# A change to a kernel

A Trainium2 kernel in raw Bass. Each change is traced through the code before it is run; then its result is given, and at the end why.

## The inputs

From the reference program:

~~~python
kernel_name = 'mk_xattn_seq_d1_seqx_r2_f32fa6'
~~~

The reference program's inputs, by name, type and shape:

~~~text
x: float32 [2, 2048, 640]
ctx_768: float32 [2, 128, 384]
L0_xattn_Wq: float32 [640, 640]
L0_xattn_Wk: float32 [384, 640]
L0_xattn_Wv: float32 [384, 640]
L0_xattn_Wq_ca: float32 [4, 640]
L0_xattn_Wk_ca: float32 [384, 640]
L0_xattn_Wv_ca: float32 [384, 640]
L0_xattn_Wout: float32 [640, 640]
L0_xattn_b_out: float32 [640]
~~~

## The kernel

This version passes the check below. Parts that the changes do not touch are left out, as marked.

~~~python
import numpy as np
import concourse.bass as bass
from concourse import mybir
from contextlib import ExitStack
F32, F32R = mybir.dt.float32, mybir.dt.float32r
ALU, ACT, AX = mybir.AluOpType, mybir.ActivationFunctionType, mybir.AxisListType
P = 128
B, S, H = 2, 2048, 640
NH, D = 8, 80
CAD = 384
NT = 4
NK = P - NT
SCALE = float(D) ** -0.5
TILES = S // P
KT = H // P
CT = CAD // P
SETS, R = 2, 4
# ... lines 18 to 20 left out
HALF = H // 2
CHUNKS = TILES // 2
ES = 2 * R
# ... lines 24 to 33 stand in the diff
    return [(i, c) for i in range(TILES)
# ... lines 35 to 40 stand in the diff
            return ctx.enter_context(nc.sbuf_tensor(name, shape, dt))
        def sem(name):
            return ctx.enter_context(nc.semaphore(name))
        ident = sb("ident", [P, P])
        one = sb("one", [P, 1])
# ... lines 46 to 53 stand in the diff
        xin = sb("xin", [P, 2, H])
        xb = sb("xb", [P, 4, R, D + 1])
# ... lines 56 to 62 left out
        with nc.sbuf_tensor("gk", [P, 4, P], F32R) as gk:
            pass
        p2x = sb("p2x", [P, TILES, NH, NT])
        with nc.sbuf_tensor("s2", [P, CT * NH, NT], F32) as s2, nc.sbuf_tensor("e2", [P, CT * NH, NT], F32) as e2:
# ... lines 67 to 73 stand in the diff
        r2 = sb("r2", [P, CT * NH])
        p2 = sb("p2", [P, CT, NH * NT])
        with nc.sbuf_tensor("ex", [P, TILES, NH, NK], F32) as ex:
# ... lines 77 to 106 stand in the diff
        def scores_of(u):
            return PS[:, 4 + 2 * u:6 + 2 * u, :]
# ... lines 109 to 111 left out
        def e_half(half):
            return half[:, 0:ES * CAD].rearrange("p (r n) -> p r n", r=ES)
        def xb_half(half):
# ... lines 115 to 122 stand in the diff
            return raws[:, :, n, half * R // 2:(half + 1) * R // 2, :]
        def nsum_of(h):
# ... lines 125 to 134 stand in the diff
        ctx_in_s, wkv_in_s, wq_in_s, wout_in_s = sem("ctx_loaded"), [sem("wk_loaded"), sem("wv_loaded")], [sem("wq_loaded0"), sem("wq_loaded1")], sem("wout_loaded")
        caT_made = sem("caT_made")
        ctxT_ps, ctxT_made, as_hi, as_made = sem("ctxT_ps"), sem("ctxT_made"), sem("as_hi"), sem("as_made")
        wqT_ps, wqT_made = sem("wqT_ps"), sem("wqT_made")
        kv_ps, kv_made = sem("kv_ps"), sem("kv_made")
        raw_ps, raw_made_a, raw_made_d = sem("raw_ps"), sem("raw_made_a"), sem("raw_made_d")
        mmh_made, mml_made, mmg_hi, mmg_made, wk2_made = sem("mmh_made"), sem("mml_made"), sem("mmg_hi"), sem("mmg_made"), sem("wk2_made")
        x_in = [sem("x_in0"), sem("x_in1")]
        xT_ps, xTh_made, xTl_made = sem("xT_ps"), sem("xTh_made"), sem("xTl_made")
# ... lines 144 to 150 stand in the diff
        xh_made, xl_made, ehi_made, elo_made, elo3_made = (sem("xh_made"), sem("xl_made"), sem("ehi_made"), sem("elo_made"),
                                                           sem("elo3_made"))
        rows_zero, aTs_zero = sem("rows_zero"), sem("aTs_zero")
        kept, reload_in, aTm_zero, aTm_ps, aTm_made = (sem("kept"), sem("reload_in"), sem("aTm_zero"), sem("aTm_ps"),
# ... lines 155 to 157 left out
        gk_made, sT_ps, e_made, pv_done, eh3_made = sem("gk_made"), sem("sT_ps"), sem("e_made"), sem("pv_done"), sem("eh3_made")
# ... lines 159 to 161 left out
        probs_made, pT_ps, pTh_made, pTl_made = sem("probs_made"), sem("pT_ps"), sem("pTh_made"), sem("pTl_made")
        out_ps, res_made = sem("out_ps"), sem("res_made")
        stored = [sem("stored0"), sem("stored1")]
        block = ctx.enter_context(nc.Block())
        x_rows = x.rearrange("b s n -> (b s) n")
        out_rows = out.rearrange("b s n -> (b s) n")
        @block.sync
        def _(sp):
            sp.dma_start(wqca_in[:, :], wqca).then_inc(stored[0], 16)
            for f in range(2):
                sp.dma_start(wq_in[:, :, f * HALF:(f + 1) * HALF], wq[:, f * HALF:(f + 1) * HALF].rearrange("(j p) n -> p j n", p=P))\
                    .then_inc(wq_in_s[f], 16)
# ... lines 174 to 184 stand in the diff
            load_x(0, 1, 1)
            for j in range(KT):
# ... lines 187 to 194 stand in the diff
                    for u in range(2):
                        sp.wait_ge(xT_ps, i + (b * TILES + u - 1))
                        load_x(b, i + u, u)
                for s in range(SETS):
# ... lines 199 to 205 left out
                    with sp.Fori(1, TILES // 4) as nkt:
                        kt = nkt * 4
                        for k in range(4):
                            sp.wait_ge(xl_made, kt + (b * 2 * TILES + s * TILES + k - 3))
                            load_xb(kt + k, k)
# ... lines 211 to 219 stand in the diff
                def store_and_load(steps):
                    with steps as ni:
# ... lines 222 to 232 left out
                for u in range(2):
                    store(TILES - 2 + u, u)
# ... lines 235 to 241 stand in the diff
            nc.gpsimd.memset(one[:, :], 1.0).then_inc(ident0, 1)
            nc.gpsimd.memset(ident[:, :], 0.0).then_inc(ident0, 1)
# ... lines 244 to 247 left out
            nc.gpsimd.affine_select(out=headmask[:, :, :], in_=headmask[:, :, :], compare_op=ALU.is_ge, fill=0.0, base=0,
                                    pattern=[[P, KT], [-D, NH]], channel_multiplier=1).then_inc(ident0, 1)
# ... lines 250 to 258 stand in the diff
                base = (CAD - 1) * P * i - (S - 1) * P * c
# ... lines 260 to 262 left out
            for n, (i, c) in enumerate(pairs):
                base = (CAD - 1) * P * i - (S - 1) * P * c
# ... lines 265 to 270 stand in the diff
                                            one[:, 0:1].broadcast_to([P, P]), ALU.mult).then_inc(gk_made, 1)
# ... lines 272 to 295 left out
                for s in range(SETS):
# ... lines 297 to 310 left out
                    with pool.Fori(1, TILES // 4 - 1) as nkt:
                        kt = nkt * 4
                        for k in range(4):
# ... lines 314 to 319 stand in the diff
                    nc.gpsimd.tensor_tensor(probs[:, u, :, 0:NK], ex[:, bass.ds(i, 1)].rearrange("p a h k -> p (a h) k"),
                                            rinv[:, bass.ds(i, 1), :].rearrange("p a h -> p (a h)").unsqueeze(2)
# ... lines 322 to 334 left out
        def _(act):
# ... lines 336 to 342 left out
            with act.Fori(0, B) as b:
# ... lines 344 to 357 left out
                def soft(i, u):
                    act.wait_ge(negmax_made, b * TILES + i + 1)
                    for h in range(NH):
                        last = nc.scalar.activation(
                            ex[:, bass.ds(i, 1), h, :].rearrange("p a k -> p (a k)"),
                            scores_of(u)[:, h // R, (h % R) * NK:(h % R + 1) * NK], ACT.Exp,
                            bias=negmax[:, u, h:h + 1], scale=SCALE, accum_out=sums[:, u, h:h + 1])
                    last.then_inc(exp_made, 1)
# ... lines 366 to 386 left out
                with act.Fori(1, TILES // 2 - 1) as ni:
                    i = ni * 2
                    for u in range(2):
                        xT(i + (u + 2), u)
                        soft(i + u, u)
# ... lines 392 to 402 stand in the diff
                    act.wait_ge(xb_in[k], b * 128 + (kt - k) * 4 + 16)
                    nc.scalar.activation(xb_half(mm_hi)[:, k, :], xb[:, k].rearrange("p r d -> p (r d)"), ACT.Copy)\
# ... lines 405 to 414 left out
                def key_exps(kt, k, next_x=True, sums_of=None):
                    for r in range(R):
# ... lines 417 to 420 left out
                        if sums_of is not None and r == (2, 0)[k]:
# ... lines 422 to 429 stand in the diff
                        key_exps(at + k, k, sums_of=(0 if s and k < 2 else None))
# ... lines 431 to 438 left out
                def hT(c):
# ... lines 440 to 483 stand in the diff
            nc.vector.memset(gs[:, :, :, 16:18], 1.0).then_inc(gs_set, 1)
# ... lines 485 to 496 stand in the diff
            with dve.Fori(0, B) as b:
# ... lines 498 to 502 left out
                def mm_low(n):
                    dve.wait_ge(mmh_made, b * KT * SETS + n + 1)
                    nc.vector.tensor_tensor(mm(mm_lo)[:, n // 2, n % 2, 0:SW].rearrange("p (r k) -> p r k", r=R), raw[:, n, :, 0:NK],
                                            mm(mm_hi)[:, n // 2, n % 2, 0:SW].bitcast(F32).rearrange("p (r k) -> p r k", r=R),
                                            ALU.subtract).then_inc(mml_made, 1)
                def gs_half(u, s, lo):
# ... lines 509 to 523 stand in the diff
                        nc.vector.tensor_copy(gs_half(u, s, 0).bitcast(F32R), g_rep(u, s)).then_inc(gs_hi, 1)
                    dve.wait_ge(gs_hi, b * 2 * TILES + i * 2 + 2)
# ... lines 526 to 534 stand in the diff
                def inv(i, u):
                    dve.wait_ge(exp_made, b * TILES + i + 1)
                    nc.vector.reciprocal(rinv[:, bass.ds(i, 1), :].rearrange("p a h -> p (a h)"), sums[:, u, :]).then_inc(rinv_made, 1)
# ... lines 538 to 552 left out
                dve.wait_ge(caT_made, 1)
                dve.wait_ge(gs_set, 4)
# ... lines 555 to 561 stand in the diff
                dve.wait_ge(as_hi, (b + 1) * CT)
                for c in range(CT):
                    nc.vector.tensor_tensor(as_half(c, 1).bitcast(F32R), ca(c), as_half(c, 0), ALU.subtract).then_inc(as_made, 1)
# ... lines 565 to 576 left out
                        inv(i + (u - 1), u)
# ... lines 578 to 589 stand in the diff
                nc.vector.tensor_reduce(mraw[:, :, :].rearrange("p c h -> p (c h)"), mpart[:, :, :].rearrange("p k n -> p n k"),
# ... lines 591 to 630 left out
                def value_rows(c):
                    at = (0, 2, 0)[c]
                    ps = PS[:, at:at + 2, 0:R * (D + 1)].rearrange("p s (r d) -> p s r d", r=R)
                    dve.wait_ge(nT_ps, b * CT + c + 1)
                    nc.vector.reciprocal(rl[:, c, :].rearrange("p (s r) -> p s r", s=SETS), ps[:, :, :, D]).then_inc(rl_made, 1)
                    dve.wait_ge(rl_made, b * CT + c + 1)
                    for s in range(SETS):
# ... lines 638 to 649 stand in the diff
                dve.wait_ge(m2_made, b + 1)
                nc.vector.tensor_tensor(s2[:, :, :], sc2, m2[:, :].unsqueeze(2).broadcast_to([P, CT * NH, NT]), ALU.subtract).then_inc(s2_made, 1)
# ... lines 652 to 655 left out
# ... lines 656 to 688 stand in the diff
            pe.wait_ge(stored[0], 16)
            pe.wait_ge(ident_made, 1)
            for j in range(KT):
                last = nc.tensor.transpose(PS[:, 0, j * NT:(j + 1) * NT], wqca_in[:, j * P:(j + 1) * P], ident[0:NT, 0:NT])
            last.then_inc(wca_ps, 1)
            pe.wait_ge(wca_made, 1)
            for h in range(NH):
# ... lines 696 to 699 left out
                for j in range(KT):
                    last = nc.tensor.transpose(flat(2 * (h % 2))[0:D, j * P:(j + 1) * P], wq_in[:, j, h * D:(h + 1) * D], ident[:, :])
                last.then_inc(wqT_ps, 1)
            pe.wait_ge(ctx_in_s, 16)
            for c in range(CT):
                for b in range(B):
                    last = nc.tensor.transpose(flat(4)[:, (c * B + b) * P:(c * B + b + 1) * P], ctx_tok[:, b, c * P:(c + 1) * P],
# ... lines 707 to 727 stand in the diff
                for r in range(R):
                    h = (n % 2) * R + r
# ... lines 730 to 736 stand in the diff
                def xT(i, u, first=False):
                    pe.wait_ge(x_in[u], b * TILES * 16 + (i - u) * 8 + 16)
# ... lines 739 to 805 left out
                with pe.Fori(1, TILES // 2 - 1) as ni:
                    i = ni * 2 + 1
                    for u in range(2):
# ... lines 809 to 830 stand in the diff
                    for c in range(CT):
# ... lines 832 to 887 left out
                def values_T(c):
                    pe.wait_ge(hs1_made, b * CT + c + 1)
                    for j in range(KT):
# ... lines 891 to 911 stand in the diff
                    for j in range(KT):
# ... lines 913 to 925 stand in the diff
                for n, (i, c) in enumerate(pairs):
                    last = mul(PS[:, p2x_bank(i), i * 32:(i + 1) * 32], sel[:, n, :], p2[:, c, :],
                               start=(n == 0 or pairs[n - 1][0] != i), stop=(n + 1 == len(pairs) or pairs[n + 1][0] != i))
                    if n + 1 == len(pairs) or (i, pairs[n + 1][0]) == (1, 2):
# ... lines 930 to 961 stand in the diff
# ... lines 962 to 973 left out
~~~

## The check

Each version is built for the chip and then run in the instruction-level simulator with its race detector on. The run must end, and the outputs must be finite and agree with the reference within bounds. A version can fail by a data race, a semaphore race, a deadlock, NaN or inf, wrong values, a read of memory that it has not written, or a refusal by the build. The simulator fills memory that was never written with NaN and refuses most reads of bytes that still belong to an earlier tile.

## Change 1, to the kernel above

~~~diff
--- before.py
+++ after.py
@@ -24,10 +24,14 @@
 AHEAD = 6
 UNITS = CT * NH // 2
 HALVES = (range(UNITS // 2), range(UNITS // 2, UNITS))
-VW_ORDER = [14, 15] + list(range(14))
+GROUPS = TILES // 2
+G2 = 2 * P
 RAW_AT = 2 * -(-KT * SETS * R * P // (2 * NH * NK))
-RELOADS = 16 * (1 + KT)
+RELOADS = 16 * KT
 MXB = CHUNKS * UNITS
+def head_pieces():
+    return [[(h, max(h * D, j * P) - j * P, min((h + 1) * D, (j + 1) * P) - j * P) for h in range(NH)
+             if h * D < (j + 1) * P and (h + 1) * D > j * P] for j in range(KT)]
 def gather_pairs():
     index = np.linspace(0, CAD - 1, S).astype(np.int64)
     assert (index == (np.arange(S) * (CAD - 1)) // (S - 1)).all()
@@ -35,6 +39,9 @@
             for c in range(index[i * P] // P, index[i * P + P - 1] // P + 1)]
 def build(nc, x, ctx_in, wq, wk, wv, wqca, wkca, wvca, wout, bout, out):
     pairs = gather_pairs()
+    pieces = head_pieces()
+    first_piece = [sum(len(pieces[k]) for k in range(j)) for j in range(KT + 1)]
+    NP = first_piece[KT]
     ctx = ExitStack()
     with ctx:
         def sb(name, shape, dt=F32):
@@ -46,8 +53,12 @@
         headmask = sb("headmask", [P, KT, NH])
         wca = sb("wca", [P, KT, NH, NT])
         sel = sb("sel", [P, len(pairs), P])
-        vT = sb("vT", [P, NH, P])
-        wh = sb("wh", [P, NH, H])
+        with nc.sbuf_tensor("wh", [P, NH, H], F32) as wh:
+            pass
+        wo_hi = sb("wo_hi", [P, KT, H], F32R)
+        with nc.sbuf_tensor("wo_in", [P, KT, H], F32) as wo_in:
+            pass
+        wo_lo = sb("wo_lo", [P, KT, H], F32R)
         mm_hi = sb("mm_hi", [P, KT * SETS * BANK], F32R)
         mm_lo = sb("mm_lo", [P, KT * SETS * BANK], F32R)
         wk2 = sb("wk2", [P, KT, NH, NT])
@@ -67,7 +78,7 @@
             pass
         mpart = sb("mpart", [P, CHUNKS, CT * NH])
         mraw = sb("mraw", [P, CT, NH])
-        caT = sb("caT", [P, B, CT, NT])
+        caT = sb("caT", [P, CT, B, NT])
         rl = sb("rl", [P, CT, NH])
         m2 = sb("m2", [P, CT * NH])
         l2 = sb("l2", [P, CT * NH])
@@ -77,30 +88,33 @@
             pass
         with (nc.sbuf_tensor("wq_in", [P, KT, H], F32) as wq_in, nc.sbuf_tensor("wkv_in", [P, 4, CT, H], F32) as wkv_in,
               nc.sbuf_tensor("ctx_tok", [P, B, CAD], F32) as ctx_tok, nc.sbuf_tensor("ctxT", [P, CT, B, P], F32) as ctxT,
-              nc.sbuf_tensor("ones_row", [1, P], F32) as ones_row, nc.sbuf_tensor("wqca_in", [NT, H], F32) as wqca_in):
+              nc.sbuf_tensor("v_tok", [P, B, H], F32) as v_tok, nc.sbuf_tensor("v_ca", [B * NT, H], F32) as v_ca,
+              nc.sbuf_tensor("wqca_in", [NT, H], F32) as wqca_in):
             pass
         with nc.sbuf_tensor("raws", [P, B, KT * SETS, R, P], F32) as raws:
             raw, raw_next = raws[:, 0], raws[:, 1]
         reserve_ex = sb("reserve_ex", [P, TILES * NH * NK])
-        with nc.sbuf_tensor("hs1", [P, CT, NH, D], F32) as hs1:
+        with (nc.sbuf_tensor("res", [P, 2, H], F32) as res, nc.sbuf_tensor("v_in", [P, H], F32) as v_in,
+              nc.sbuf_tensor("bias", [P, H], F32) as bias):
             pass
         xT_hi = sb("xT_hi", [P, 2, KT, P], F32R)
         xT_lo = sb("xT_lo", [P, 2, KT, P], F32R)
-        with nc.sbuf_tensor("kT", [P, NH, B, P], F32) as kT, nc.sbuf_tensor("vT_next", [D, NH, P], F32) as vT_next:
+        with nc.sbuf_tensor("kT", [P, NH, B, P], F32) as kT:
             pass
         with nc.sbuf_tensor("gT", [P, SETS, S], F32R) as gT:
             with nc.sbuf_tensor("aTm", [P, R, CAD], F32R) as aTm:
                 pass
             with nc.sbuf_tensor("e", [P, ES, CAD], F32) as e:
                 pass
+            with nc.sbuf_tensor("hs1", [P, CT, NH, D], F32) as hs1:
+                pass
         with nc.sbuf_tensor("ns0", [D + 1, R, CAD], F32) as ns0, nc.sbuf_tensor("ns1", [D + 1, R, CAD], F32) as ns1:
             pass
         with nc.sbuf_tensor("hs1T", [P, CT, KT, P], F32) as hs1T:
             pass
         probs = sb("probs", [P, 2, NH, P])
-        pT_hi = sb("pT_hi", [P, 2, NH, P], F32R)
-        pT_lo = sb("pT_lo", [P, 2, NH, P], F32R)
-        res = sb("res", [P, 2, H])
+        pT_hi = sb("pT_hi", [P, NH, 2, P], F32R)
+        pT_lo = sb("pT_lo", [P, NH, 2, P], F32R)
         PS = ctx.enter_context(nc.psum_tensor("PS", [P, 8, BANK], F32))
         def flat(first, banks=2):
             return PS[:, first:first + banks, :].rearrange("p b n -> p (b n)")
@@ -115,8 +129,10 @@
             return half[:, ES * CAD:ES * CAD + 4 * R * (D + 1)].rearrange("p (k n) -> p k n", k=4)
         def mm(half):
             return half[:, :].rearrange("p (k s n) -> p k s n", k=KT, s=SETS)
-        def vw(half):
-            return half[:, :].rearrange("p (h f n) -> p h f n", h=NH, f=2)
+        def vp(half):
+            return half[:, 0:NP * P].rearrange("p (k n) -> p k n", k=NP)
+        def oT(half):
+            return half[:, NP * P:NP * P + KT * G2].rearrange("p (j n) -> p j n", j=KT)
         def raw_ps_of(n, half):
             return PS[:, 2 * (n % 4) + half, :].rearrange("p (r b k) -> p b r k", r=R // 2, b=B)
         def raw_to(n, half):
@@ -125,10 +141,8 @@
             return (ns0, ns1)[h // R][:, h % R, :]
         def p2x_bank(i):
             return 2 if i < 2 else 5
-        def vw_bank(n):
-            return (4 if VW_ORDER.index(n) < 2 else 6) + n % 2
         raw_kept = nc.dram_tensor("raw_kept", (P, KT * SETS, R, P), F32, kind="Internal").ap()
-        vT_kept = nc.dram_tensor("vT_kept", (D, NH, P), F32, kind="Internal").ap()
+        v_kept = nc.dram_tensor("v_kept", (B, P, H), F32, kind="Internal").ap()
         sel_made, mask_made, gs_set = sem("sel_made"), sem("mask_made"), sem("gs_set")
         ident0, ident_made = sem("ident0"), sem("ident_made")
         wca_ps, wca_made = sem("wca_ps"), sem("wca_made")
@@ -144,7 +158,10 @@
         sc_ps, top_made, negmax_made, exp_made = sem("sc_ps"), sem("top_made"), sem("negmax_made"), sem("exp_made")
         gs_hi, gs_made, gT_ps, gT_made = sem("gs_hi"), sem("gs_made"), sem("gT_ps"), sem("gT_made")
         rinv_made = sem("rinv_made")
-        vw_ps, vwh_made, vwl_made = sem("vw_ps"), sem("vwh_made"), sem("vwl_made")
+        v_ps, v_made, v_saved, v_loaded, bias_in = sem("v_ps"), sem("v_made"), sem("v_saved"), sem("v_loaded"), sem("bias_in")
+        wo_hi_made, wo_made, vp_zero, vph_made, vpl_made = (sem("wo_hi_made"), sem("wo_made"), sem("vp_zero"), sem("vph_made"),
+                                                            sem("vpl_made"))
+        oT_ps, oTh_made, oTl_made, xbias = sem("oT_ps"), sem("oTh_made"), sem("oTl_made"), sem("xbias")
         aT_ps, aT_made = sem("aT_ps"), sem("aT_made")
         mx_ps, mx_made, asm_hi, asm_made = sem("mx_ps"), sem("mx_made"), sem("asm_hi"), sem("asm_made")
         xb_in = [sem(f"xb_in{k}") for k in range(4)]
@@ -174,11 +191,6 @@
             sp.dma_start(ctx_tok[:, :, :], ctx_in.rearrange("b t n -> t b n")).then_inc(ctx_in_s, 16)
             for w, ready in ((wk, 0), (wkca, 1), (wv, 2), (wvca, 3)):
                 sp.dma_start(wkv_in[:, ready], w.rearrange("(c p) n -> p c n", p=P)).then_inc(wkv_in_s[ready // 2], 16)
-            sp.wait_ge(mask_made, 3)
-            sp.wait_ge(rows_zero, 3)
-            sp.dma_start(vT[D:D + 1, 0, :], ones_row[:, :]).then_inc(stored[1], 16)
-            sp.wait_ge(kv_made, 2 * NH)
-            sp.dma_start(vT_kept, vT_next[:, :, :]).then_inc(reload_in, 16)
             def load_x(b, i, u):
                 sp.dma_start(xin[:, u, :], x_rows[bass.ds(i * P + b * S, P), :]).then_inc(x_in[u], 16)
             load_x(0, 0, 0)
@@ -187,8 +199,11 @@
                 sp.wait_ge(raw_made_a, (j + 1) * SETS)
                 sp.wait_ge(raw_made_d, (j + 1) * SETS)
                 sp.dma_start(raw_kept[:, j * SETS:(j + 1) * SETS], raw_next[:, j * SETS:(j + 1) * SETS]).then_inc(kept, 16)
-            sp.dma_start(wh[0:D, :, :], wout.rearrange("(h d) n -> d h n", d=D)).then_inc(wout_in_s, 16)
-            sp.dma_start(wh[D:D + 1, 0, :], bout.rearrange("(a n) -> a n", a=1)).then_inc(wout_in_s, 16)
+            sp.dma_start(wo_in[:, :, :], wout.rearrange("(j p) n -> p j n", p=P)).then_inc(wout_in_s, 16)
+            sp.wait_ge(v_made, 3)
+            sp.dma_start(v_kept[:, 0:NK].rearrange("b k n -> k b n"), v_tok[0:NK, :, :]).then_inc(v_saved, 16)
+            for b in range(B):
+                sp.dma_start(v_kept[b, NK:P], v_ca[b * NT:(b + 1) * NT, :]).then_inc(v_saved, 16)
             for b in range(B):
                 with sp.Fori(1, TILES // 2) as ni:
                     i = ni * 2
@@ -211,9 +226,10 @@
                 sp.wait_ge(xT_ps, (b + 1) * TILES)
                 load_x(b, 0, 0)
                 load_x(b, 1, 1)
-                if b + 1 < B:
-                    sp.wait_ge(vw_ps, (b + 1) * 2 * NH)
-                    sp.dma_start(vT[0:D], vT_kept).then_inc(reload_in, 16)
+                sp.wait_ge(sc_ps, (b + 1) * TILES)
+                sp.wait_ge(v_saved, 48)
+                sp.dma_start(v_in[:, :], v_kept[b]).then_inc(v_loaded, 16)
+                sp.dma_start(bias[:, :], bout.partition_broadcast(P)).then_inc(bias_in, 16)
                 def store(i, u):
                     sp.wait_ge(res_made, i + (b * TILES + 2))
                     sp.dma_start(out_rows[bass.ds(i * P + b * S, P), :], res[:, u, :]).then_inc(stored[u], 16)
@@ -235,7 +251,7 @@
                     if b + 1 < B:
                         load_x(b + 1, u, u)
             for u in range(2):
-                sp.wait_ge(stored[u], 16 + B * TILES // 2 * 16)
+                sp.wait_ge(stored[u], (1 - u) * 16 + B * TILES // 2 * 16)
             sp.wait_ge(kept, KT * 16)
         @block.gpsimd
         def _(pool):
@@ -250,9 +266,6 @@
             pool.wait_ge(ident0, 4)
             nc.gpsimd.affine_select(out=headmask[:, :, :], in_=headmask[:, :, :], compare_op=ALU.is_gt, fill=0.0, base=D,
                                     pattern=[[-P, KT], [D, NH]], channel_multiplier=-1).then_inc(mask_made, 1)
-            nc.gpsimd.memset(ones_row[:, :], 1.0).then_inc(mask_made, 1)
-            pool.wait_ge(mask_made, 2)
-            nc.gpsimd.memset(ones_row[:, NK:P], 0.0).then_inc(mask_made, 1)
             nc.gpsimd.memset(sel[:, :, :], 1.0).then_inc(sel_made, 1)
             pool.wait_ge(sel_made, 1)
             for n, (i, c) in enumerate(pairs):
@@ -265,6 +278,12 @@
                 nc.gpsimd.affine_select(out=sel[:, n, :], in_=sel[:, n, :], compare_op=ALU.is_gt, fill=0.0,
                                         base=(S - 1) - base, pattern=[[-(CAD - 1), P]],
                                         channel_multiplier=S - 1).then_inc(sel_made, 1)
+            pool.wait_ge(wout_in_s, 16)
+            for j in range(KT):
+                nc.gpsimd.tensor_tensor(wo_hi[:, j, :], wo_in[:, j, :], one[:, 0:1].broadcast_to([P, H]), ALU.mult).then_inc(wo_hi_made, 1)
+            for j in range(KT):
+                pool.wait_ge(wo_hi_made, j + 1)
+                nc.gpsimd.tensor_tensor(wo_lo[:, j, :], wo_in[:, j, :], wo_hi[:, j, :].bitcast(F32), ALU.subtract).then_inc(wo_made, 1)
             with pool.Fori(0, B) as b:
                 def key_stack(s, kt, k):
                     nc.gpsimd.tensor_tensor(gk[:, k, :], gT[:, s, bass.ds(kt * P, P)].bitcast(F32),
@@ -314,6 +333,15 @@
                             step(kt, k)
                     for k in range(4):
                         step(TILES - 4, k, last=True)
+                pool.wait_ge(pv_done, (b + 1) * 128)
+                for half in (mm_hi, mm_lo):
+                    nc.gpsimd.tensor_tensor(half[:, 0:NP * P], one[:, 0:1].broadcast_to([P, NP * P]), one[:, 0:1].broadcast_to([P, NP * P]),
+                                            ALU.subtract).then_inc(vp_zero, 1)
+                for j in range(KT):
+                    for k, (h, c0, c1) in enumerate(pieces[j]):
+                        pool.wait_ge(vph_made, b * NP + first_piece[j] + k + 1)
+                        nc.gpsimd.tensor_tensor(vp(mm_lo)[:, first_piece[j] + k, c0:c1], v_in[:, j * P + c0:j * P + c1],
+                                                vp(mm_hi)[:, first_piece[j] + k, c0:c1].bitcast(F32), ALU.subtract).then_inc(vpl_made, 1)
                 pool.wait_ge(rinv_made, (b + 1) * TILES)
                 pool.wait_ge(s2_ps, b + 1)
                 def normalise(i, u, p2x_part=None):
@@ -392,11 +420,6 @@
                         g(i + u)
                 soft(TILES - 2, 0)
                 g(TILES - 2)
-                def vw_high(*ns):
-                    for n in ns:
-                        act.wait_ge(vw_ps, b * 2 * NH + VW_ORDER.index(n) + 1)
-                        nc.scalar.activation(vw(mm_hi)[:, n // 2, n % 2, :], PS[:, vw_bank(n), 0:HALF], ACT.Copy).then_inc(vwh_made, 1)
-                vw_high(14, 15)
                 g(TILES - 1)
                 soft(TILES - 1, 1)
                 def x_high(kt, k):
@@ -422,8 +445,6 @@
                             take_sums(sums_of, (0, 2)[k])
                     nc.scalar.activation(e_half(mm_hi)[:, k % 2 * R + R - 1, :], PS[:, 3 + R, 0:CAD], ACT.Exp, scale=SCALE)\
                         .then_inc(eh3_made, 1)
-                for u in range(2):
-                    act.wait_ge(stored[u], b * TILES // 2 * 16 + 16)
                 for s in range(SETS):
                     at = s * TILES
                     for k in range(4):
@@ -440,44 +461,58 @@
                     act.wait_ge(hT_ps, b * CT + c + 1)
                     nc.scalar.activation(hs1T[:, c].rearrange("p k n -> p (k n)"), flat((4, 2, 4)[c])[:, 0:H],
                                          ACT.Copy).then_inc(hT_made, 1)
-                vw_high(0, 1, 2, 3)
+                def v_high(j):
+                    for k, (h, c0, c1) in enumerate(pieces[j]):
+                        nc.scalar.activation(vp(mm_hi)[:, first_piece[j] + k, c0:c1], v_in[:, j * P + c0:j * P + c1], ACT.Copy)\
+                            .then_inc(vph_made, 1)
+                act.wait_ge(v_loaded, b * 16 + 16)
+                act.wait_ge(vp_zero, b * 2 + 2)
+                v_high(0)
                 hT(0)
-                vw_high(4, 5)
+                v_high(1)
                 hT(1)
-                vw_high(6, 7)
+                v_high(2)
                 hT(2)
-                vw_high(8, 9)
+                v_high(3)
+                v_high(4)
                 act.wait_ge(s2_made, b + 1)
                 nc.scalar.activation(e2[:, :, :], s2[:, :, :], ACT.Exp, scale=SCALE).then_inc(e2_made, 1)
-                vw_high(10, 11)
-                def pT(i, u, ring=True):
+                def pT(i, u, g):
                     act.wait_ge(pT_ps, b * TILES + i + 1)
-                    if ring:
-                        act.wait_ge(out_ps, b * TILES + i + (-1))
-                    nc.scalar.activation(pT_hi[:, u].rearrange("p h n -> p (h n)"), flat(2 * u), ACT.Copy).then_inc(pTh_made, 1)
-                pT(0, 0, False)
-                vw_high(12, 13)
-                pT(1, 1, False)
-                with act.Fori(1, TILES // 2) as ni:
-                    i = ni * 2
-                    for u in range(2):
-                        pT(i + u, u)
+                    act.wait_ge(oT_ps, b * GROUPS * KT + g * KT)
+                    nc.scalar.activation(pT_hi[:, :, u, :], flat(0).rearrange("p (h n) -> p h n", h=NH), ACT.Copy).then_inc(pTh_made, 1)
+                def oT_high(g, first=False):
+                    if not first:
+                        act.wait_ge(out_ps, b * TILES + g * 2)
+                    for j in range(KT):
+                        act.wait_ge(oT_ps, b * GROUPS * KT + g * KT + (j + 1))
+                        nc.scalar.activation(oT(mm_hi)[:, j, :], PS[:, 2 + j % 2, 0:G2], ACT.Copy).then_inc(oTh_made, 1)
+                pT(0, 0, 0)
+                pT(1, 1, 0)
+                oT_high(0, True)
+                pT(2, 0, 1)
+                pT(3, 1, 1)
+                with act.Fori(1, GROUPS - 1) as g:
+                    oT_high(g)
+                    pT(g * 2 + 2, 0, g + 1)
+                    pT(g * 2 + 3, 1, g + 1)
+                oT_high(GROUPS - 1)
         @block.vector
         def _(dve):
             nc.vector.memset(gs[:, :, :, :], 0.0).then_inc(gs_set, 1)
             nc.vector.memset(wh[64:P], 0.0).then_inc(rows_zero, 1)
             dve.wait_ge(wca_ps, 1)
-            dve.wait_ge(mask_made, 3)
+            dve.wait_ge(mask_made, 1)
             for j in range(KT):
                 last = nc.vector.tensor_tensor(wca[:, j], PS[:, 0, j * NT:(j + 1) * NT].unsqueeze(1).broadcast_to([P, NH, NT]),
                                                headmask[:, j, :].unsqueeze(2).broadcast_to([P, NH, NT]), ALU.mult)
             last.then_inc(wca_made, 1)
-            for rows in (kT, vT):
-                nc.vector.memset(rows[64:P], 0.0).then_inc(rows_zero, 1)
+            nc.vector.memset(kT[64:P], 0.0).then_inc(rows_zero, 1)
             nc.vector.memset(as_[:, :, :, :], 0.0).then_inc(gs_set, 1)
             nc.vector.memset(xb[:, :, :, :], 1.0).then_inc(gs_set, 1)
             nc.vector.memset(aTs[:, :, :, :].bitcast(F32), 0.0).then_inc(aTs_zero, 1)
-            nc.vector.memset(res[:, :, :], 0.0).then_inc(res_made, 1)
+            nc.vector.memset(mpart[:, :, :], 0.0).then_inc(res_made, 1)
+            dve.wait_ge(res_made, 1)
             nc.vector.memset(mpart[:, :, :], 0.0).then_inc(mx_made, 1)
             nc.vector.memset(mraw[:, :, :], 0.0).then_inc(mx_made, 1)
             dve.wait_ge(gs_set, 1)
@@ -485,12 +520,15 @@
             dve.wait_ge(ctxT_ps, 1)
             nc.vector.tensor_copy(ctxT[:, :, :, :].rearrange("p c b n -> p (c b n)"), flat(4)[:, 0:B * CAD]).then_inc(ctxT_made, 1)
             dve.wait_ge(ctxT_made, 1)
-            nc.vector.tensor_copy(caT[:, :, :, :], ctxT[:, :, :, NK:P].rearrange("p c b t -> p b c t")).then_inc(caT_made, 1)
+            nc.vector.tensor_copy(caT[:, :, :, :], ctxT[:, :, :, NK:P]).then_inc(caT_made, 1)
             for h in range(NH):
                 dve.wait_ge(kv_ps, h + 1)
-                nc.vector.tensor_copy(kT[0:D, h].rearrange("p b n -> p (b n)"), PS[0:D, 4 + h % 4, 0:B * P])
-                for b, to in enumerate((vT, vT_next)):
-                    nc.vector.tensor_copy(to[0:D, h], PS[0:D, 4 + h % 4, (B + b) * P:(B + b + 1) * P]).then_inc(kv_made, 1)
+                nc.vector.tensor_copy(kT[0:D, h].rearrange("p b n -> p (b n)"), PS[0:D, 4 + h % 4, 0:B * P]).then_inc(kv_made, 1)
+            for b in range(B):
+                dve.wait_ge(v_ps, b + 1)
+                nc.vector.tensor_copy(v_tok[:, b].rearrange("p (f n) -> p f n", f=2), PS[:, 2 * b:2 * b + 2, 0:HALF]).then_inc(v_made, 1)
+            dve.wait_ge(v_ps, B + 1)
+            nc.vector.tensor_copy(v_ca[:, :].rearrange("p (f n) -> p f n", f=2), PS[0:B * NT, 4:6, 0:HALF]).then_inc(v_made, 1)
             for n in range(KT * SETS):
                 dve.wait_ge(raw_ps, n + 1)
                 nc.vector.tensor_copy(raw_to(n, 1), raw_ps_of(n, 1)).then_inc(raw_made_d, 1)
@@ -509,15 +547,14 @@
                     return gs[:, u, s * R:(s + 1) * R, 8 * lo:8 * lo + 8].rearrange("p r (a t) -> p r a t", a=2)
                 def g_rep(u, s):
                     return g_of(u)[:, s].unsqueeze(2).broadcast_to([P, R, 2, NT])
-                def soft(i, u, first=False, between=None):
+                def soft(i, u, first=False):
                     dve.wait_ge(sc_ps, b * TILES + i + 1)
                     def maxima():
                         if not first:
                             dve.wait_ge(exp_made, b * TILES + i + (-1))
                         nc.vector.tensor_reduce(top[:, u, :].rearrange("p (s r) -> p s r", s=SETS), scores_of(u)[:, :, 0:SW].rearrange("p s (r k) -> p s r k", r=R),
                                                 AX.X, ALU.max).then_inc(top_made, 1)
-                    if between is None:
-                        maxima()
+                    maxima()
                     if not first:
                         dve.wait_ge(gT_ps, b * TILES + i + (-1))
                     for s in range(SETS):
@@ -526,9 +563,6 @@
                     for s in range(SETS):
                         last = nc.vector.tensor_tensor(gs_half(u, s, 1).bitcast(F32R), g_rep(u, s), gs_half(u, s, 0), ALU.subtract)
                     last.then_inc(gs_made, 1)
-                    if between is not None:
-                        between()
-                        maxima()
                     dve.wait_ge(top_made, b * TILES + i + 1)
                     dve.wait_ge(gs_made, b * TILES + i + 1)
                     nc.vector.tensor_scalar(negmax[:, u, :], top[:, u, :], -SCALE, None, ALU.mult).then_inc(negmax_made, 1)
@@ -555,7 +589,7 @@
                 def as_half(c, lo):
                     return as_[:, c, :, 0:16].rearrange("p h (a l t) -> p h a l t", a=2, l=2)[:, :, :, lo, :]
                 def ca(c):
-                    return caT[:, bass.ds(b, 1), c, :].rearrange("p a t -> p (a t)").unsqueeze(1).unsqueeze(1)\
+                    return caT[:, c, bass.ds(b, 1), :].rearrange("p a t -> p (a t)").unsqueeze(1).unsqueeze(1)\
                         .broadcast_to([P, NH, 2, NT])
                 for c in range(CT):
                     nc.vector.tensor_copy(as_half(c, 0).bitcast(F32R), ca(c)).then_inc(as_hi, 1)
@@ -578,12 +612,7 @@
                 soft(TILES - 2, 0)
                 units(CHUNKS - 2, range(UNITS))
                 inv(TILES - 2, 0)
-                def vw_low(*ns):
-                    for n in ns:
-                        dve.wait_ge(vwh_made, b * 2 * NH + VW_ORDER.index(n) + 1)
-                        nc.vector.tensor_tensor(vw(mm_lo)[:, n // 2, n % 2, :], PS[:, vw_bank(n), 0:HALF],
-                                                vw(mm_hi)[:, n // 2, n % 2, :].bitcast(F32), ALU.subtract).then_inc(vwl_made, 1)
-                soft(TILES - 1, 1, between=lambda: vw_low(14, 15))
+                soft(TILES - 1, 1)
                 units(CHUNKS - 1, range(UNITS), 4)
                 inv(TILES - 1, 1)
                 dve.wait_ge(mx_made, (b + 1) * MXB + 2)
@@ -638,12 +667,9 @@
                         last = nc.vector.tensor_tensor(hs1[:, c, s * R:(s + 1) * R, :], ps[:, s, :, 0:D],
                                                        rl[:, c, s * R:(s + 1) * R].unsqueeze(2).broadcast_to([P, R, D]), ALU.mult)
                     last.then_inc(hs1_made, 1)
-                vw_low(0, 1)
                 value_rows(0)
                 value_rows(1)
-                vw_low(2, 3)
                 value_rows(2)
-                vw_low(4, 5, 6, 7, 8, 9)
                 dve.wait_ge(s2_ps, b + 1)
                 sc2 = PS[:, 0, 0:CT * NH * NT].rearrange("p (g t) -> p g t", t=NT)
                 nc.vector.tensor_reduce(m2[:, :], sc2, AX.X, ALU.max).then_inc(m2_made, 1)
@@ -656,33 +682,46 @@
                 dve.wait_ge(r2_made, b + 1)
                 nc.vector.tensor_tensor(p2[:, :, :].rearrange("p c (h t) -> p (c h) t", t=NT), e2[:, :, :],
                                         r2[:, :].unsqueeze(2).broadcast_to([P, CT * NH, NT]), ALU.mult).then_inc(p2_made, 1)
-                vw_low(10, 11)
                 def pT(i, u):
                     dve.wait_ge(pTh_made, b * TILES + i + 1)
-                    nc.vector.tensor_tensor(pT_lo[:, u].rearrange("p h n -> p (h n)"), flat(2 * u),
-                                            pT_hi[:, u].bitcast(F32).rearrange("p h n -> p (h n)"), ALU.subtract).then_inc(pTl_made, 1)
+                    nc.vector.tensor_tensor(pT_lo[:, :, u, :], flat(0).rearrange("p (h n) -> p h n", h=NH),
+                                            pT_hi[:, :, u, :].bitcast(F32), ALU.subtract).then_inc(pTl_made, 1)
                 def take_p2x(n, i0, i1):
                     dve.wait_ge(p2x_ps, 2 * b + n + 1)
                     nc.vector.tensor_copy(p2x[:, i0:i1].rearrange("p i h t -> p (i h t)"), PS[:, p2x_bank(i0), i0 * 32:i1 * 32])\
                         .then_inc(p2x_made, 1)
-                take_p2x(0, 0, 2)
+                def oT_low(g):
+                    for j in range(KT):
+                        dve.wait_ge(oTh_made, b * GROUPS * KT + g * KT + (j + 1))
+                        nc.vector.tensor_tensor(oT(mm_lo)[:, j, :], PS[:, 2 + j % 2, 0:G2], oT(mm_hi)[:, j, :].bitcast(F32),
+                                                ALU.subtract).then_inc(oTl_made, 1)
+                def add_bias(i, u):
+                    dve.wait_ge(x_in[u], b * TILES * 16 + (TILES // 2 + 1) * 16 + (i - u) * 8)
+                    nc.vector.tensor_tensor(xin[:, u, :], xin[:, u, :], bias[:, :], ALU.add).then_inc(xbias, 1)
                 def add_x(i, u):
                     dve.wait_ge(out_ps, b * TILES + i + 1)
-                    dve.wait_ge(x_in[u], b * TILES * 16 + (TILES // 2 + 1) * 16 + (i - u) * 8)
-                    dve.wait_ge(stored[u], 16 + b * (TILES // 2) * 16 + (i - u) * 8)
+                    dve.wait_ge(xbias, b * TILES + i + 1)
+                    dve.wait_ge(stored[u], (1 - u) * 16 + b * (TILES // 2) * 16 + (i - u) * 8)
                     nc.vector.tensor_tensor(res[:, u, :].rearrange("p (f n) -> p f n", f=2), PS[:, 4 + 2 * u:6 + 2 * u, 0:HALF],
                                             xin[:, u, :].rearrange("p (f n) -> p f n", f=2), ALU.add).then_inc(res_made, 1)
+                def group(g, last=False):
+                    oT_low(g)
+                    if not last:
+                        pT(g * 2 + 2, 0)
+                    add_bias(g * 2, 0)
+                    add_x(g * 2, 0)
+                    if not last:
+                        pT(g * 2 + 3, 1)
+                    add_bias(g * 2 + 1, 1)
+                    add_x(g * 2 + 1, 1)
+                dve.wait_ge(bias_in, b * 16 + 16)
+                take_p2x(0, 0, 2)
                 pT(0, 0)
                 take_p2x(1, 2, TILES)
-                vw_low(12, 13)
-                with dve.Fori(0, TILES // 2 - 1) as ni:
-                    i = ni * 2
-                    for u in range(2):
-                        pT(i + (u + 1), 1 - u)
-                        add_x(i + u, u)
-                pT(TILES - 1, 1)
-                add_x(TILES - 2, 0)
-                add_x(TILES - 1, 1)
+                pT(1, 1)
+                with dve.Fori(0, GROUPS - 1) as g:
+                    group(g)
+                group(GROUPS - 1, True)
         @block.tensor
         def _(pe):
             mul = nc.tensor.matmul
@@ -707,21 +746,34 @@
                                                ident[:, :])
             last.then_inc(ctxT_ps, 1)
             pe.wait_ge(ctxT_made, 1)
+            pe.wait_ge(wkv_in_s[0], 32)
             for h in range(NH):
                 if h >= 4:
-                    pe.wait_ge(kv_made, 2 * (h - 3))
-                for a in range(2):
-                    pe.wait_ge(wkv_in_s[a], 32)
-                    ps = PS[0:D, 4 + h % 4, a * B * P:(a + 1) * B * P].rearrange("p (b n) -> p b n", b=B)
-                    for w, t0, t1 in ((2 * a, 0, NK), (2 * a + 1, NK, P)):
-                        for c in range(CT):
-                            last = mul(ps[:, :, t0:t1], wkv_in[:, w, c, h * D:(h + 1) * D], ctxT[:, c, :, t0:t1],
-                                       start=(c == 0), stop=(c == CT - 1))
+                    pe.wait_ge(kv_made, h - 3)
+                ps = PS[0:D, 4 + h % 4, 0:B * P].rearrange("p (b n) -> p b n", b=B)
+                for w, t0, t1 in ((0, 0, NK), (1, NK, P)):
+                    for c in range(CT):
+                        last = mul(ps[:, :, t0:t1], wkv_in[:, w, c, h * D:(h + 1) * D], ctxT[:, c, :, t0:t1],
+                                   start=(c == 0), stop=(c == CT - 1))
                 last.then_inc(kv_ps, 1)
+            pe.wait_ge(wkv_in_s[1], 32)
             pe.wait_ge(wqT_made, NH)
+            for b in range(B):
+                for c in range(CT):
+                    for f in range(2):
+                        last = mul(PS[0:NK, 2 * b + f, 0:HALF], ctxT[:, c, b, 0:NK], wkv_in[:, 2, c, f * HALF:(f + 1) * HALF],
+                                   start=(c == 0), stop=(c == CT - 1))
+                last.then_inc(v_ps, 1)
+            pe.wait_ge(kv_made, NH)
+            pe.wait_ge(caT_made, 1)
+            for c in range(CT):
+                for f in range(2):
+                    last = mul(PS[0:B * NT, 4 + f, 0:HALF], caT[:, c].rearrange("p b t -> p (b t)"), wkv_in[:, 3, c, f * HALF:(f + 1) * HALF],
+                               start=(c == 0), stop=(c == CT - 1))
+            last.then_inc(v_ps, 1)
             for n in range(KT * SETS):
-                if n < 2:
-                    pe.wait_ge(kv_made, 2 * R * (n + 1))
+                if n < 3:
+                    pe.wait_ge(v_made, n + 1)
                 if n >= 4:
                     pe.wait_ge(raw_made_a, n - 3)
                     pe.wait_ge(raw_made_d, n - 3)
@@ -730,7 +782,6 @@
                     last = mul(flat(2 * (n % 4))[:, r * B * P:(r + 1) * B * P], wh[:, h, (n // 2) * P:(n // 2 + 1) * P],
                                kT[:, h].rearrange("p b n -> p (b n)"), start=True, stop=True)
                 last.then_inc(raw_ps, 1)
-            pe.wait_ge(stored[1], 16)
             pe.wait_ge(raw_made_a, KT * SETS - 1)
             pe.wait_ge(raw_made_d, KT * SETS - 1)
             with pe.Fori(0, B) as b:
@@ -809,22 +860,10 @@
                         step(i + u, 1 - u, chunk=ni + (-1), pairs=HALVES[u])
                 pe.wait_ge(gT_made, (b + 1) * TILES - 2)
                 step(TILES - 1, 1, next_x=False, chunk=CHUNKS - 2, pairs=range(UNITS), spaced=2)
-                def vw_product(*ns):
-                    for n in ns:
-                        h, f = n // 2, n % 2
-                        if VW_ORDER.index(n) >= 2:
-                            pe.wait_ge(vwl_made, b * 2 * NH + VW_ORDER.index(n) - 1)
-                        mul(PS[:, vw_bank(n), 0:HALF], vT[:, h, :], wh[:, h, f * HALF:(f + 1) * HALF],
-                            start=True, stop=True).then_inc(vw_ps, 1)
-                pe.wait_ge(wout_in_s, 32)
-                pe.wait_ge(reload_in, 16 + b * RELOADS)
                 pe.wait_ge(exp_made, (b + 1) * TILES - 1)
-                vw_product(14, 15)
                 g_stack(TILES - 1, 1)
                 pe.wait_ge(gT_made, (b + 1) * TILES)
                 for p in range(UNITS):
-                    if p == 2:
-                        pe.wait_ge(vwl_made, b * 2 * NH + 2)
                     pair_scores(CHUNKS - 1, p, 4)
                 pe.wait_ge(asm_made, b + 1)
                 for s in range(SETS):
@@ -891,21 +930,16 @@
                         last = nc.tensor.transpose(flat((4, 2, 4)[c])[:, j * P:(j + 1) * P],
                                                    hs1[:, c].rearrange("p h d -> p (h d)")[:, j * P:(j + 1) * P], ident[:, :])
                     last.then_inc(hT_ps, 1)
-                vw_product(0, 1)
                 pe.wait_ge(nsa_made, (b + 1) * R)
                 pe.wait_ge(nsd_made, (b + 1) * R)
                 sums_T(0)
                 sums_T(1)
-                vw_product(2, 3)
                 pe.wait_ge(hs1_made, b * CT + 1)
                 sums_T(2)
                 values_T(0)
-                vw_product(4, 5)
                 values_T(1)
-                vw_product(6, 7)
                 pe.wait_ge(hT_made, b * CT + 1)
                 values_T(2)
-                vw_product(8, 9)
                 pe.wait_ge(wk2_made, b + 1)
                 for c in range(CT):
                     pe.wait_ge(hT_made, b * CT + c + 1)
@@ -913,13 +947,12 @@
                         last = mul(PS[:, 0, c * 32:(c + 1) * 32], hs1T[:, c, j, :], wk2[:, j].rearrange("p h t -> p (h t)"),
                                    start=(j == 0), stop=(j == KT - 1))
                 last.then_inc(s2_ps, 1)
-                vw_product(10, 11)
                 def pT(i, u, first=False):
                     pe.wait_ge(probs_made, b * TILES + i + 1)
                     if not first:
-                        pe.wait_ge(pTl_made, b * TILES + i + (-1))
+                        pe.wait_ge(pTl_made, b * TILES + i)
                     for h in range(NH):
-                        last = nc.tensor.transpose(flat(2 * u)[:, h * P:(h + 1) * P], probs[:, u, h, :], ident[:, :])
+                        last = nc.tensor.transpose(flat(0)[:, h * P:(h + 1) * P], probs[:, u, h, :], ident[:, :])
                     last.then_inc(pT_ps, 1)
                 pe.wait_ge(sel_made, 1 + 2 * len(pairs))
                 pe.wait_ge(p2_made, b + 1)
@@ -930,32 +963,45 @@
                         last.then_inc(p2x_ps, 1)
                     if (i, pairs[min(n + 1, len(pairs) - 1)][0]) == (4, 5):
                         pT(0, 0, True)
-                def output(i, u, first=False):
-                    pe.wait_ge(pTl_made, b * TILES + i + 1)
+                def heads_T(g, first=False):
+                    pe.wait_ge(pTl_made, b * TILES + g * 2 + 2)
+                    for j in range(KT):
+                        if not (first and j < 2):
+                            pe.wait_ge(oTl_made, b * GROUPS * KT + g * KT + (j - 1))
+                        for n, (vv, pp) in enumerate(((mm_hi, pT_hi), (mm_lo, pT_hi), (mm_hi, pT_lo))):
+                            for k, (h, c0, c1) in enumerate(pieces[j]):
+                                last = mul(PS[:, 2 + j % 2, 0:G2], vp(vv)[:, first_piece[j] + k, :],
+                                           pp[:, h].rearrange("p u n -> p (u n)"),
+                                           start=(n == 0 and k == 0), stop=(n == 2 and k + 1 == len(pieces[j])))
+                        last.then_inc(oT_ps, 1)
+                def output(g, u, first=False):
                     if not first:
-                        pe.wait_ge(res_made, 1 + b * TILES + i + (-1))
-                    for h in range(NH):
-                        if first and i == 0:
-                            pe.wait_ge(vwl_made, b * 2 * NH + max(VW_ORDER.index(2 * k + 1) + 1 for k in range(h + 1)))
-                        for n, (l, rr) in enumerate(((pT_hi, mm_hi), (pT_hi, mm_lo), (pT_lo, mm_hi))):
+                        pe.wait_ge(res_made, 1 + b * TILES + g * 2 + (u - 1))
+                    for j in range(KT):
+                        pe.wait_ge(oTl_made, b * GROUPS * KT + g * KT + (j + 1))
+                        for n, (l, rr) in enumerate(((mm_hi, wo_hi), (mm_hi, wo_lo), (mm_lo, wo_hi))):
                             for f in range(2):
-                                last = mul(PS[:, 4 + 2 * u + f, 0:HALF], l[:, u, h, :], vw(rr)[:, h, f, :],
-                                           start=(h == 0 and n == 0), stop=(h == NH - 1 and n == 2))
+                                last = mul(PS[:, 4 + 2 * u + f, 0:HALF], oT(l)[:, j, u * P:(u + 1) * P], rr[:, j, f * HALF:(f + 1) * HALF],
+                                           start=(j == 0 and n == 0), stop=(j == KT - 1 and n == 2))
                     last.then_inc(out_ps, 1)
-                vw_product(12, 13)
                 pe.wait_ge(p2x_made, 2 * b + 2)
-                pT(1, 1, True)
+                pT(1, 1)
+                pe.wait_ge(vpl_made, (b + 1) * NP)
+                heads_T(0, True)
+                pT(2, 0)
+                pe.wait_ge(wo_made, KT)
                 output(0, 0, True)
-                pT(2, 0)
-                output(1, 1, True)
-                with pe.Fori(1, TILES // 2 - 1) as ni:
-                    i = ni * 2
-                    for u in range(2):
-                        pT(i + (u + 1), 1 - u)
-                        output(i + u, u)
-                pT(TILES - 1, 1)
-                output(TILES - 2, 0)
-                output(TILES - 1, 1)
+                pT(3, 1)
+                output(0, 1, True)
+                with pe.Fori(1, GROUPS - 1) as g:
+                    heads_T(g)
+                    pT(g * 2 + 2, 0)
+                    output(g, 0)
+                    pT(g * 2 + 3, 1)
+                    output(g, 1)
+                heads_T(GROUPS - 1)
+                output(GROUPS - 1, 0)
+                output(GROUPS - 1, 1)
 _INS = ['x', 'ctx_768', 'L0_xattn_Wq', 'L0_xattn_Wk', 'L0_xattn_Wv', 'L0_xattn_Wq_ca', 'L0_xattn_Wk_ca', 'L0_xattn_Wv_ca',
         'L0_xattn_Wout', 'L0_xattn_b_out']
 def kernel(**inputs):
~~~

### Trace

1. Hunks in order.
 - Constants: `VW_ORDER` goes; `GROUPS`, `G2`, `head_pieces` arrive; `RELOADS` becomes `16 * KT`.
 - SBUF: `vT`, `vT_next`, `ones_row` go. `wo_hi`/`wo_in`/`wo_lo` overlay `wh`. `v_tok`, `v_ca` join the `ex` overlay. `res`, `v_in`, `bias` go where `xT_hi`/`xT_lo` lie. `hs1` moves above `gT`. `caT` and `pT_*` are reordered.
 - Semaphores: `vw_*` go; `v_*`, `vp*`, `wo_*`, `oT*`, `xbias`, `bias_in` arrive. `stored[1]` loses its initial 16.
 - SP: stores `v_kept`, loads `wo_in`, `v_in`, `bias`.
 - Pool: splits wout, zeroes `mm_*`, makes the low V pieces.
 - ACT: loses the `stored` waits; gains `v_high`, `oT_high`.
 - DVE: V copies, `oT_low`, `add_bias`, regrouped output.
 - PE: V products in banks 0-5, `heads_T` in banks 2-3, `pT` transposes only in banks 0-1.

2. Can the prologue PSUM writes collide? V for b uses banks 2b and 2b+1, after `pe.wait_ge(wqT_made, NH)`. The context rows use banks 4-5 after `kv_made` reaches 8. `raw` n=0,1,2 takes banks 0-1, 2-3, 4-5 after `v_made` 1, 2, 3; n=3 takes 6-7, freed by `kv_made` 8. DVE copies kv, then V, then raw, the same order as PE produces them. No collision or cycle.

3. Are the wout bytes safe? `wh` is 20480 bytes; `wo_hi` covers 0-12800 and `wo_in` 12800-25600. The load follows the `raw_made` waits for all j, hence PE's reads of `wh`. Pool waits `wout_in_s` 16 before writing `wo_hi`. `wo_lo[:, j]` replaces `wo_in[:, j]` element for element after `wo_hi_made` j+1. Closed.

4. Are the V pieces complete? Head edges at multiples of 80 and tile edges at multiples of 128 give 12 pieces: `NP * P` is 1536, and `oT` takes 1280 more, within 5120. Zeroing follows `pv_done` 128(b+1). ACT waits `vp_zero` 2b+2, and the low half waits each `vph_made`. PE waits `vpl_made` 12(b+1). All bytes read are written. GpSimd touches only SBUF here.

5. Does the output ring lock or reuse a bank early? For g=1, j=0, bank 2 was last used by j=4 of g=0, which needs `oTl_made` 5, while `heads_T` waits for 4. However, `output(0, u)` earlier on PE waits for j+1 = 5. For j=2 the wait is g*5+1, which releases j=0. ACT `pT(2,0,1)` waits `oT_ps` 5; `oT_high(1)` waits `out_ps` 2; PE issues `pT(2,0)`, `output(0,0)`, `pT(3,1)`, `output(0,1)` in matching order with DVE's `group(0)`. In the last group, g=7, `last=True` skips tiles 16 and 17. No cycle.

6. Do the counts still fit? `stored[0]` starts at 16 from `wqca_in`, `stored[1]` at 0; `(1 - u) * 16` agrees. `res_made` keeps its extra 1 through the first `mpart` memset, which DVE waits for before the second. `mask_made` 1 is reached. Before, `reload_in` totalled 16+16+80 = 112 if the reloads are as the old `16 + b * RELOADS` implies; now it can reach 80. The raw reload waits are left out, so whether one retains an offset cannot be settled.

7. Where does `hs1` lie now? It starts at `gT` + 16384, over `e` and `aTm`; `pT_lo` covers 16384-24576 later. DVE writes `hs1` after `nT_ps`, and PE transposes it before pT work. The old `res` lay at 24576-29696, overlapping `e` (16384-28672), which explains the removed ACT waits on `stored`. That hazard leaves with `res`.

8. What does the new place of `res` require? `res` is 2*640*4 = 5120 bytes; `xT_hi` is 2*5*128*4 = 5120. They coincide, slot by slot; `v_in` and `bias` each cover one half of `xT_lo`. Within a batch `add_x` follows `out_ps`, after the PE score reads. `v_in` and `bias` load after `sc_ps` 16(b+1). Those close.

9. Across batches: SP ends batch 0 with `store(TILES - 2 + u, u)`, which reads `res[:, u]`, then `load_x(b + 1, u, u)`. Batch 1's first transposes wait only for `x_in[u]` on PE, after which `xT_hi[:, u]` is written in the bytes of that store. What waits for the store to have read? `stored[u]` is waited by `add_x`, late in batch 1, and at the very end; the ACT waits are deleted. The Trainium skill's DMA page says that later completion on one engine's queue implies an earlier descriptor finished reading, which favours silicon here, since both 128-row transfers use the same engines. Yet it names the completion semaphore as the ordering an author has, and no printed semaphore wait supplies it. The left-out xT lines had no `res` to guard before.

10. The same question for `v_tok`. Its offset in the overlay is 12800+30720+3072+3072 = 49664, ending at 54784; `ex` uses 3968 bytes a tile, so tiles 12 (47616-51584) and 13 overwrite it in batch 0. The reader is `sp.dma_start(v_kept[:, 0:NK]..., v_tok[0:NK...]).then_inc(v_saved, 16)`. `v_saved` is a new name, and its only wait is `sp.wait_ge(v_saved, 48)`, after `sc_ps` 16. ACT's `soft` waits `negmax_made` alone. So the write over `v_tok` is not ordered after that read by any semaphore; only the queue position of later `load_x` transfers separates them.

11. Weighing: the ring, pieces and banks hold. DMA reads, among them those of `res` by the last stores and of `v_tok` by the V save, have lost or never had a completion wait before ACT overwrites the bytes. The `v_tok` one comes first, in batch 0. Whether the detector credits queue order is the open point, and the unseen reload waits leave a smaller chance of a hang. The forecast is a data race.

Verdict before the run: it fails with a data race (chance of passing: 45 in 100).

### Result

The version read memory that it had not written, or went out of bounds.

~~~text
RuntimeError: Attempt to read data for psum tensor PS (id: 1) accessed memory that's partially uninitialized
~~~

## Trying a fix

The message names the psum tensor PS and partly unwritten memory, but no partitions. The new DVE copy into `v_tok[:, b]` reads `PS[:, 2 * b:2 * b + 2, 0:HALF]`, 128 partitions. Its PE products write `PS[0:NK, 2 * b + f, 0:HALF]`, and `NK` is 124. Earlier printed writes there are the wq transposes, on `0:D`, and 20 columns of bank 0 for `wca`. Partitions 124 to 127 are therefore largely unwritten when `v_ps` lets DVE read. Step 2 checked banks, not partitions. The copy must stop at `NK`; widening the products would compute rows that no one needs, since SP saves only `v_tok[0:NK]` and takes the other four rows from `v_ca`. The other new PSUM reads match their writes: `v_ca` and `kT` use equal partition ranges, and `oT`, `pT` and the output use all 128.

~~~diff
--- before.py
+++ after.py
@@ -527,5 +527,5 @@
             for b in range(B):
                 dve.wait_ge(v_ps, b + 1)
-                nc.vector.tensor_copy(v_tok[:, b].rearrange("p (f n) -> p f n", f=2), PS[:, 2 * b:2 * b + 2, 0:HALF]).then_inc(v_made, 1)
+                nc.vector.tensor_copy(v_tok[0:NK, b].rearrange("p (f n) -> p f n", f=2), PS[0:NK, 2 * b:2 * b + 2, 0:HALF]).then_inc(v_made, 1)
             dve.wait_ge(v_ps, B + 1)
             nc.vector.tensor_copy(v_ca[:, :].rearrange("p (f n) -> p f n", f=2), PS[0:B * NT, 4:6, 0:HALF]).then_inc(v_made, 1)
~~~

Both sides of the copy now cover the 124 partitions that PE wrote and SP later saves, and no count or space total changes. What remains is what the early stop hid: the DMA reads of steps 9 and 10, which ring order before later `load_x` writes likely covers, and left-out waits on `reload_in` or `rows_zero`, whose totals the change lowered. These leave a moderate chance of a second failure. Chance of passing: 70 in 100.

The patched version deadlocked.

~~~text
DeadlockException: Deadlock detected!
simulate(): machine quiescent with 17 timeline(s) still parked — deadlock:
  Core 0: ACT waits for SP, SP waits for PE, PE waits for ACT.
  The program has branches, so an instruction said to be still to come may never run.
  Core 0: ACT is stuck at I-1312 (EventSemaphore, just before kernel.py:384): reload_in (Sem176) is 0 and must be >= 16. SP I-293 (DMACopy, kernel.py:247) would add 16, but comes 63 instructions after I-5792, where SP is stuck; 4 more instructions would add to it
~~~

### A second try, on top of the first

The uninitialized read is gone; a deadlock that it hid now shows. ACT waits for `reload_in` 16 while it is 0, at a left-out line, likely `16 + b * RELOADS` at the start of a batch. The change deleted the prologue store of `vT_next` that gave those 16. Five DMAs remain, 80 in all, `RELOADS`; SP reaches the named one only 63 instructions after the point where it waits for PE, and PE waits for ACT. Step 6 left this open. A repair can supply 16 before SP enters the batches, without waiting on ACT's batch work, making batch 1's likely 96 reachable. The `v_tok` save stands there, after `raw_made_a` and `v_made`. Giving it `reload_in` also orders its read before `ex` is written, step 10's concern. SP then needs `v_saved` 32 and `reload_in` 16.

~~~diff
--- before.py
+++ after.py
@@ -202,5 +202,5 @@
             sp.dma_start(wo_in[:, :, :], wout.rearrange("(j p) n -> p j n", p=P)).then_inc(wout_in_s, 16)
             sp.wait_ge(v_made, 3)
-            sp.dma_start(v_kept[:, 0:NK].rearrange("b k n -> k b n"), v_tok[0:NK, :, :]).then_inc(v_saved, 16)
+            sp.dma_start(v_kept[:, 0:NK].rearrange("b k n -> k b n"), v_tok[0:NK, :, :]).then_inc(reload_in, 16)
             for b in range(B):
                 sp.dma_start(v_kept[b, NK:P], v_ca[b * NT:(b + 1) * NT, :]).then_inc(v_saved, 16)
@@ -228,5 +228,6 @@
                 load_x(b, 1, 1)
                 sp.wait_ge(sc_ps, (b + 1) * TILES)
-                sp.wait_ge(v_saved, 48)
+                sp.wait_ge(v_saved, 32)
+                sp.wait_ge(reload_in, 16)
                 sp.dma_start(v_in[:, :], v_kept[b]).then_inc(v_loaded, 16)
                 sp.dma_start(bias[:, :], bout.partition_broadcast(P)).then_inc(bias_in, 16)
~~~

The save needs only prologue work, so ACT gets its 16, and 16 + 80 meets a likely batch 1 wait for 96. SP still waits for all three V stores before loading `v_in`; later reloads come after that wait, so the mixed counts should not race. Open risks are a left-out wait of another form, the `res` bytes of step 9, which ring order likely covers, and anything in the untested output path. Chance of passing: 66 in 100.

The patched version passed the check.

The patched version passed: the narrowed copy and the 16 on `reload_in` cure both faults that the runs showed. It was not run on a chip. ACT's wait for the `v_tok` save takes the place of its wait for the `vT_kept` store, so nothing of the change is given up. The form `16 + b * RELOADS` and the wait's place remain guesses at left-out lines; the pass fits them but does not print them.

## Why change 1 failed

Two rules decide the case. The first comes from the check: a read may touch only PSUM that has been written. Before the change the value product was written and copied on the same partitions, `0:D`, so nothing could stick out.

The second is counting: a wait ends only if the increments that can come before it reach its count. Before the change the `vT_kept` store supplied the first 16 in the prologue. The change deleted it, which leaves only the reloads inside the batches, behind the very wait that they would have to satisfy.

On a chip the stray PSUM rows alone would likely leave the outputs unharmed (not run): the store takes only `v_tok[0:NK, :, :]`, so those four rows never reach `v_kept`. The missing increment is different: a wait that cannot be satisfied would hang there too.

The trace in hindsight. Step 2 went wrong by omission. It tested the V product's banks for collisions and ordering, but never compared partition extents, though both ranges and NK were printed. Step 11 repeated the miss when it said that the banks hold.

Step 6 had the second fault in hand: it saw the `reload_in` total fall to 80 and asked whether a left-out wait keeps an offset. Step 11 weighed that as a smaller chance of a hang and forecast a data race instead.

Step 11 took the missing completion waits of steps 9 and 10 for a race, although both steps had named the queue order. Within one ring a later packet's write comes after an earlier packet's read. In step 9 the last store and the next `load_x` have 128 rows each and use the same 16 engines. In step 10, by the engine-count rule on the Trainium skill's DMA page, the 124-row save uses 4 engines, all of which a later `load_x` also uses. The wait on the x load therefore covers both reads. The patched version passed the race detector with the stores of step 9 untouched; for step 10 the save's increment now goes to `reload_in`, so that pass does not test the queue order alone.

To carry over. When a change adds a matmul into a partition slice of PSUM, compare the partition and column ranges of the evacuating copy with those written, and check what earlier writes covered the remainder. When a change deletes a DMA or another instruction that increments a semaphore, find every wait that counted its increment, and check that what remains can reach the count without depending on that wait.
